# A change to a kernel

A Trainium2 kernel in Tile for eight cores. Each change is traced through the code before it is run; then its result is given, and at the end why.

## The inputs

From the reference program:

~~~python
kernel_name = 'mk_decoder_preln_d1_seqx_r4_6a5b68'
~~~

The reference program's inputs, by name, type and shape, before any split over the cores:

~~~text
x: bfloat16 [16, 256, 512]
ctx_2048: bfloat16 [16, 256, 512]
L0_attn_wq: bfloat16 [1024, 512]
L0_attn_wk: bfloat16 [256, 512]
L0_attn_wv: bfloat16 [128, 512]
L0_attn_wo: bfloat16 [512, 512]
L0_attn_lambda_q1: bfloat16 [16]
L0_attn_lambda_k1: bfloat16 [16]
L0_attn_lambda_q2: bfloat16 [16]
L0_attn_lambda_k2: bfloat16 [16]
L0_ffn_gate_w: bfloat16 [8, 512]
L0_ffn_w_gate: bfloat16 [8, 512, 352]
L0_ffn_w_up: bfloat16 [8, 512, 352]
L0_ffn_w_down: bfloat16 [8, 352, 512]
L0_ffn_sw_gate: bfloat16 [512, 1408]
L0_ffn_sw_up: bfloat16 [512, 1408]
L0_ffn_sw_down: bfloat16 [1408, 512]
L0_ffn_shared_gate_w: bfloat16 [512, 1]
~~~

## The kernel

This version passes the check below.

~~~python
import math
import numpy as np
import concourse.bass as bass
import concourse.tile as tile
from concourse import mybir
from concourse.libnrt import ArmIdentity, get_dma_mask_from_physical
F16 = mybir.dt.float16
F32 = mybir.dt.float32
BF = mybir.dt.bfloat16
ACT = mybir.ActivationFunctionType
ALU = mybir.AluOpType
U32 = mybir.dt.uint32
I32 = mybir.dt.int32
AX = mybir.AxisListType
BOUND = 60.0 * 60.0
LAMBDA_INIT = 0.8 - 0.6 * math.exp(-0.3 * 12)
def input_shard_spec():
    all8 = ("core_a", "core_b", "hbm")
    return {"x": (all8, None, None), "ctx_2048": (all8, None, None)}
def _tables():
    inv = 1.0 / 10000.0 ** (np.arange(0, 16, 2, dtype=np.float32) / 16)
    fr = np.arange(256, dtype=np.float32)[:, None] * inv[None]
    cos, sin = np.cos(fr), np.sin(fr)
    ck = np.concatenate([cos, cos], -1)
    sk = np.concatenate([-sin, sin], -1)
    tab = np.concatenate([ck * 0.25, sk * 0.25, ck, sk], -1).astype(np.float32).reshape(2, 128, 64)
    km = np.zeros((32, 128))
    qm = np.zeros((32, 128))
    for b in range(32):
        for t in range(4):
            km[b, 4 * b + t] = -(2.0 ** (-20 + 36 * t))
            qm[b, 4 * b + t] = 2.0 ** (-36 * t)
        qm[b, : 4 * b] = 2.0**36
    return np.concatenate(
        [np.eye(128), tab[0], tab[1], np.tile(km, (4, 1)), np.tile(qm, (4, 1))], -1
    ).astype(np.float32)
def _mix(*streams):
    live = [[g, n, 0] for g, n in streams]
    while live:
        s = min(live, key=lambda v: (v[2] + 1) / v[1])
        try:
            next(s[0])
            s[2] += 1
            yield
        except StopIteration:
            live.remove(s)
def _chain(*gens):
    for g in gens:
        yield from g
_PA = {}
def _core(node, logical):
    if not _PA:
        for k in range(512):
            a = ArmIdentity(k, n=512)
            _PA[a.node_id_4, a.logical] = a.pa
    return _PA[node, logical]
def kernel(tc, ins, outs):
    nc = tc.nc
    x_d, ctx_d = ins["x"], ins["ctx_2048"]
    const = nc.inline_tensor(_tables(), name="consts")
    CAP = 128
    NEXP = 8
    x1d = nc.dram_tensor("x1d", [4, 128, 512], F32)
    xgd = [nc.dram_tensor(f"xgd{b}", [NEXP * CAP + 128, 512], F16) for b in range(2)]
    ygd = [nc.dram_tensor(f"ygd{b}", [NEXP * CAP + 128, 512], BF) for b in range(2)]
    with tc.tile_pool(name="w", bufs=1) as wp, tc.tile_pool(name="s", bufs=1) as sp, tc.tile_pool(
        name="e", bufs=3
    ) as ep, tc.tile_pool(name="t", bufs=2) as tp, tc.tile_pool(name="q", bufs=4) as qp, tc.tile_pool(
        name="r3", bufs=3
    ) as rp3, tc.tile_pool(name="p2", bufs=6) as pp2, tc.tile_pool(
        name="ps", bufs=3, space=bass.MemoryType.PSUM
    ) as psS, tc.tile_pool(name="pm", bufs=2, space=bass.MemoryType.PSUM) as psM:
        x_sb = [sp.tile([128, 512], BF, name=f"x_sb{t}", tag=f"xy{t}") for t in range(4)]
        xv = x_d[:, :, :].rearrange("b (t p) f -> p (b t) f", p=128)
        for t in range(2):
            nc.sync.dma_start(out=x_sb[t][:], in_=xv[:, t, :])
        cst = tp.tile([128, 384], F32, name="cst", tag="pt")
        rope_t = wp.tile([128, 128], F32, name="rope_t")
        nc.sync.dma_start(out=cst[:, 0:128], in_=const[:, 0:128])
        nc.sync.dma_start(out=rope_t[:], in_=const[:, 128:256])
        nc.sync.dma_start(out=cst[:, 128:384], in_=const[:, 256:512])
        wnat = sp.tile([128, 15, 512], BF, name="wnat", tag="big")
        nc.sync.dma_start(out=wnat[:, 8:10], in_=ins["L0_attn_wk"][:, :].rearrange("(t p) f -> p t f", p=128))
        nc.sync.dma_start(out=wnat[:, 10:11], in_=ins["L0_attn_wv"][:, :].rearrange("(t p) f -> p t f", p=128))
        nc.sync.dma_start(out=wnat[:, 0:4], in_=ins["L0_attn_wq"][0:512, :].rearrange("(t p) f -> p t f", p=128))
        nc.sync.dma_start(out=wnat[:, 4:8], in_=ins["L0_attn_wq"][512:1024, :].rearrange("(t p) f -> p t f", p=128))
        for t in range(2, 4):
            nc.sync.dma_start(out=x_sb[t][:], in_=xv[:, t, :])
        nc.sync.dma_start(out=wnat[:, 11:15], in_=ins["L0_attn_wo"][:, :].rearrange("(t p) f -> p t f", p=128))
        ctx_sb = wp.tile([128, 4, 512], BF, name="ctx_sb")
        nc.sync.dma_start(out=ctx_sb[:], in_=ctx_d[:, :, :].rearrange("b (t p) f -> p (b t) f", p=128))
        lam = wp.tile([128, 4, 16], BF, name="lam")
        for i, n in enumerate(["q1", "k1", "q2", "k2"]):
            nc.sync.dma_start(out=lam[:, i, :], in_=ins["L0_attn_lambda_" + n][:].partition_broadcast(128))
        gw = wp.tile([8, 512], BF, name="gw")
        nc.sync.dma_start(out=gw[:], in_=ins["L0_ffn_gate_w"][:, :])
        gT = wp.tile([128, 4, 9], BF, name="gT")
        nc.sync.dma_start(out=gT[:, :, 8:9], in_=ins["L0_ffn_shared_gate_w"][:, :].rearrange("(k p) o -> p k o", p=128))
        s_g = wp.tile([128, 4, 1408], BF, name="s_g")
        s_u = wp.tile([128, 4, 1408], BF, name="s_u")
        s_d = wp.tile([128, 11, 512], BF, name="s_d")
        nc.sync.dma_start(out=s_g[:], in_=ins["L0_ffn_sw_gate"][:, :].rearrange("(k p) f -> p k f", p=128))
        nc.sync.dma_start(out=s_u[:], in_=ins["L0_ffn_sw_up"][:, :].rearrange("(k p) f -> p k f", p=128))
        nc.sync.dma_start(out=s_d[:], in_=ins["L0_ffn_sw_down"][:, :].rearrange("(k p) f -> p k f", p=128))
        zt = wp.tile([128, 512], F16, name="zt")
        nc.gpsimd.memset(zt[:], 0.0)
        for b in range(2):
            nc.sync.dma_start(
                out=xgd[b][:, :].rearrange("(a p) f -> p a f", p=128), in_=zt[:].unsqueeze(1).to_broadcast([128, NEXP + 1, 512])
            )
            nc.sync.dma_start(out=ygd[b][NEXP * CAP : NEXP * CAP + 128, :], in_=zt[:].bitcast(BF))
        def load_expert(e):
            wgu = ep.tile([128, 2, 4, 384], BF, name="wgu")
            wdn = ep.tile([128, 3, 512], BF, name="wdn")
            nc.gpsimd.memset(wgu[:, :, :, 352:384], 0.0)
            nc.sync.dma_start(out=wgu[:, 0, :, 0:352], in_=ins["L0_ffn_w_gate"][e, :, :].rearrange("(k p) f -> p k f", p=128))
            nc.sync.dma_start(out=wgu[:, 1, :, 0:352], in_=ins["L0_ffn_w_up"][e, :, :].rearrange("(k p) f -> p k f", p=128))
            nc.sync.dma_start(out=wdn[:, 0:2], in_=ins["L0_ffn_w_down"][e, 0:256, :].rearrange("(k p) f -> p k f", p=128))
            nc.sync.dma_start(out=wdn[0:96, 2], in_=ins["L0_ffn_w_down"][e, 256:352, :])
            return wgu, wdn
        idb = wp.tile([128, 128], BF, name="idb")
        idh = wp.tile([128, 128], F16, name="idh")
        km = wp.tile([128, 4, 128], BF, name="km")
        qm = wp.tile([128, 2, 128], BF, name="qm")
        nc.vector.tensor_copy(idb[:], cst[:, 0:128])
        nc.vector.tensor_copy(idh[:], cst[:, 0:128])
        nc.vector.tensor_copy(km[:], cst[:, 128:256].unsqueeze(1).to_broadcast([128, 4, 128]))
        nc.vector.tensor_copy(qm[:], cst[:, 256:384].unsqueeze(1).to_broadcast([128, 2, 128]))
        mhalf = wp.tile([128, 1], F32, name="mhalf")
        nc.vector.memset(mhalf[:], -0.5)
        onesf = wp.tile([128, 1], F32, name="onesf")
        nc.vector.memset(onesf[:], 1.0)
        onesb = wp.tile([128, 128], F16, name="onesb")
        nc.gpsimd.memset(onesb[:], 1.0)
        before = wp.tile([128, 128], F16, name="before")
        nc.gpsimd.affine_select(
            out=before[:], in_=onesb[:], pattern=[[1, 128]], compare_op=ALU.is_gt, fill=0.0, base=0, channel_multiplier=-1
        )
        iota8 = wp.tile([128, 8], F32, name="iota8")
        base8 = wp.tile([128, 8], F32, name="base8")
        nc.gpsimd.iota(iota8[:], pattern=[[1, 8]], base=0, channel_multiplier=0, allow_small_or_imprecise_dtypes=True)
        nc.gpsimd.iota(base8[:], pattern=[[CAP, 8]], base=0, channel_multiplier=0, allow_small_or_imprecise_dtypes=True)
        hsel = wp.tile([128, 4], BF, name="hsel")
        nc.gpsimd.memset(hsel[:], 0.0)
        for j in range(4):
            nc.gpsimd.memset(hsel[32 * j : 32 * j + 32, j : j + 1], 1.0)
        flag = wp.tile([128, 8], F32, name="flag")
        nc.vector.memset(flag[:], 0.0)
        kmax = wp.tile([4, 4], F32, name="kmax")
        lp = wp.tile([128, 2, 16], F32, name="lp")
        l12 = wp.tile([128, 2], F32, name="l12")
        nlam = wp.tile([128, 1], F32, name="nlam")
        def lambdas():
            nc.vector.tensor_tensor(lp[:], lam[:, 0:4:2, :], lam[:, 1:4:2, :], op=ALU.mult)
            nc.vector.tensor_reduce(l12[:], lp[:], axis=AX.X, op=ALU.add)
            nc.scalar.activation(l12[:], l12[:], ACT.Exp)
            nc.vector.tensor_tensor(nlam[:], l12[:, 1:2], l12[:, 0:1], op=ALU.subtract)
            nc.vector.tensor_scalar(nlam[:], nlam[:], -LAMBDA_INIT, 1.0 - LAMBDA_INIT, op0=ALU.add, op1=ALU.mult)
        def layernorm(dst, src, scale=1.0):
            st = tp.tile([128, 6], F32, name="st")
            mv = tp.tile([128, 2], F32, name="mv")
            rs = tp.tile([128, 1], F32, name="rs")
            nc.vector.bn_stats(st[:], src)
            nc.vector.bn_aggr(mv[:], st[:])
            nc.gpsimd.tensor_scalar(rs[:], mv[:, 1:2], 1e-5, None, op0=ALU.add)
            nc.gpsimd.tensor_tensor(rs[:], rs[:], mhalf[:], op=ALU.pow)
            if scale != 1.0:
                nc.gpsimd.tensor_scalar(rs[:], rs[:], scale, None, op0=ALU.mult)
            nc.vector.tensor_scalar(dst, src, mv[:, 0:1], rs[:], op0=ALU.subtract, op1=ALU.mult)
        def transpose_tok(dstT, src, tt):
            p = psM.tile([128, 4, 128], F16, name="pm")
            for k in range(4):
                nc.tensor.transpose(p[:, k, :], src[:, k * 128 : (k + 1) * 128], idh[:])
            nc.scalar.copy(dstT[:, :, tt * 128 : (tt + 1) * 128], p[:])
        wT = wp.tile([128, 4, 1408], BF, name="wT")
        woT = wp.tile([128, 4, 512], BF, name="woT")
        def tr_w(dst, t0, n, col0):
            for k in range(4):
                p = psM.tile([128, 512], BF, name="pm")
                for j in range(n):
                    nc.tensor.transpose(p[:, j * 128 : (j + 1) * 128], wnat[:, t0 + j, k * 128 : (k + 1) * 128], idb[:])
                o = dst[:, k, col0 : col0 + n * 128]
                if k % 2:
                    nc.scalar.copy(o, p[:, : n * 128])
                else:
                    nc.vector.tensor_copy(o, p[:, : n * 128])
        x1 = [sp.tile([128, 512], F32, name=f"x1_{t}") for t in range(4)]
        class Attention:
            def __init__(self, b):
                self.b = b
                self.qT = {}
            def cs(self, qt, i):
                return rope_t[:, qt * 64 + i * 16 : qt * 64 + i * 16 + 16]
            def rope(self, ps, nh, c, s):
                t1 = rp3.tile([128, nh, 16], F16, name="rt1", tag="rt")
                t2 = rp3.tile([128, nh, 2, 8], F16, name="rt2", tag="rt")
                pv = ps.rearrange("p (h d) -> p h d", d=16)
                pr = ps.rearrange("p (h a d) -> p h a d", a=2, d=8)
                nc.vector.tensor_tensor(t1[:], pv, c.unsqueeze(1).to_broadcast([128, nh, 16]), op=ALU.mult)
                for a in range(2):
                    nc.vector.tensor_tensor(
                        t2[:, :, a, :], pr[:, :, 1 - a, :],
                        s[:, a * 8 : a * 8 + 8].unsqueeze(1).to_broadcast([128, nh, 8]), op=ALU.mult,
                    )
                return t1, t2[:].rearrange("p h a d -> p h (a d)")
            def q_proj(self, i):
                qpad = self.qpad[i] = sp.tile([128, 2, 8, 4, 32], F16, name=f"qpad{i}")
                nc.gpsimd.memset(qpad[:], 0.0)
                for qt in range(2):
                    ps = psM.tile([128, 512], F32, name="pm")
                    for k in range(4):
                        nc.tensor.matmul(ps[:], self.xnT[:, k, qt * 128 : qt * 128 + 128], wT[:, k, i * 512 : i * 512 + 512], start=k == 0, stop=k == 3)
                    t1, t2 = self.rope(ps[:], 32, self.cs(qt, 0), self.cs(qt, 1))
                    for kvb in range(2):
                        o = qpad[:, qt, kvb * 4 : kvb * 4 + 4, :, 0:16].rearrange("p r j d -> p j r d")
                        a1 = t1[:, kvb * 16 : kvb * 16 + 16, :].rearrange("p (j r) d -> p j r d", r=4)
                        a2 = t2[:, kvb * 16 : kvb * 16 + 16, :].rearrange("p (j r) d -> p j r d", r=4)
                        nc.gpsimd.tensor_tensor(o, a1, a2, op=ALU.add)
                    yield
            def prologue(self):
                b = self.b
                self.xnT = rp3.tile([128, 4, 256], F16, name="xnT", tag="xT")
                self.qpad = {}
                kpad = sp.tile([128, 2, 4, 4, 32], F16, name="kpad")
                self.kT = tp.tile([128, 4, 256], F16, name="kT")
                self.vaug = tp.tile([128, 2, 8, 17], F16, name="vaug")
                nc.gpsimd.memset(kpad[:], 0.0)
                nc.gpsimd.memset(kpad[:, :, :, :, 16:17], 1.0)
                nc.gpsimd.memset(self.vaug[:, :, :, 16:17], 1.0)
                for qt in range(2):
                    xn = tp.tile([128, 512], F16, name="xn")
                    layernorm(xn[:], x_sb[b * 2 + qt][:])
                    transpose_tok(self.xnT, xn, qt)
                    yield
                if b == 0:
                    tr_w(wT, 8, 3, 1024)
                    tr_w(wT, 0, 4, 0)
                    tr_w(wT, 4, 4, 512)
                for qt in range(2):
                    ps = psM.tile([128, 512], F32, name="pm")
                    for k in range(4):
                        nc.tensor.matmul(ps[:, 0:384], self.xnT[:, k, qt * 128 : qt * 128 + 128], wT[:, k, 1024:1408], start=k == 0, stop=k == 3)
                    t1, t2 = self.rope(ps[:, 0:256], 16, self.cs(qt, 2), self.cs(qt, 3))
                    nc.gpsimd.tensor_tensor(
                        kpad[:, qt, :, :, 0:16].rearrange("p a j d -> p (a j) d"), t1[:], t2, op=ALU.add
                    )
                    nc.scalar.copy(self.vaug[:, qt, :, 0:16], ps[:, 256:384].rearrange("p (h d) -> p h d", d=16))
                    yield
                for qt in range(2):
                    p = psM.tile([128, 4, 128], F16, name="pm")
                    for a in range(4):
                        nc.tensor.transpose(p[:, a, :], kpad[:, qt, a].rearrange("p j d -> p (j d)"), idh[:])
                    nc.scalar.copy(self.kT[:, :, qt * 128 : qt * 128 + 128], p[:])
                    yield
                yield from self.q_proj(0)
            def q_transpose(self, s0):
                i, kvb = s0
                if s0 not in self.qT:
                    self.qT[s0] = qp.tile([128, 4, 256], F16, name="qT")
                for qt in range(2):
                    p = psM.tile([128, 4, 128], F16, name="pm")
                    for g in range(4):
                        nc.tensor.transpose(p[:, g, :], self.qpad[i][:, qt, kvb * 4 + g].rearrange("p j d -> p (j d)"), idh[:])
                    nc.scalar.copy(self.qT[s0][:, :, qt * 128 : qt * 128 + 128], p[:])
                    yield
            def pass1(self, s0):
                i, kvb = s0
                kb = i * 2 + kvb
                yield from self.q_transpose(s0)
                qT = self.qT[s0]
                for qt in range(2):
                    nk = 128 * (qt + 1)
                    gpb = 512 // nk
                    for g0 in range(0, 4, gpb):
                        for jp in range(2):
                            ps = psS.tile([128, 2, gpb, nk], F32, name="pss")
                            for j2 in range(2):
                                j = jp * 2 + j2
                                nc.tensor.matmul(
                                    ps[:, j2, :, nk - 128 : nk], qm[32 * j : 32 * j + 32, 0, :], km[32 * j : 32 * j + 32, 0:gpb, :],
                                    start=True, stop=False, tile_position=(32 * j, 0), skip_group_check=True,
                                )
                            for gg in range(gpb):
                                for j2 in range(2):
                                    j = jp * 2 + j2
                                    nc.tensor.matmul(
                                        ps[:, j2, gg, :], qT[32 * j : 32 * j + 32, g0 + gg, qt * 128 : qt * 128 + 128],
                                        self.kT[32 * j : 32 * j + 32, kb, 0:nk],
                                        start=False, stop=True, tile_position=(32 * j, 0), skip_group_check=True,
                                    )
                            nc.vector.tensor_reduce(
                                self.qpad[i][:, qt, kvb * 4 + g0 : kvb * 4 + g0 + gpb, jp * 2 : jp * 2 + 2, 16:17].rearrange("p g j o -> p j (g o)"),
                                ps[:], axis=AX.X, op=ALU.max, negate=True,
                            )
                            yield
                yield from self.q_transpose(s0)
            def pass2(self, s0):
                i, kvb = s0
                kb = i * 2 + kvb
                on = self.on_t[kvb]
                qT = self.qT[s0]
                for rp in range(2):
                    pts = []
                    for r2 in range(2):
                        rr = rp * 2 + r2
                        pt = tp.tile([128, 4, 384], F16, name="pt")
                        pts.append(pt)
                        for jp in range(2):
                            ps = psS.tile([128, 2, 512], F32, name="pss")
                            for j2 in range(2):
                                j = jp * 2 + j2
                                nc.tensor.matmul(
                                    ps[:, j2, 0:384].rearrange("p (t q) -> p t q", q=128)[:, 0:3:2, :],
                                    km[32 * j : 32 * j + 32, 0, :], qm[32 * j : 32 * j + 32],
                                    start=True, stop=False, tile_position=(32 * j, 0), skip_group_check=True,
                                )
                            for lo, hi, kc in ((256, 384, 128), (0, 256, 0)):
                                for j2 in range(2):
                                    j = jp * 2 + j2
                                    nc.tensor.matmul(
                                        ps[:, j2, lo:hi], self.kT[32 * j : 32 * j + 32, kb, kc : kc + 128], qT[32 * j : 32 * j + 32, rr, kc:256],
                                        start=False, stop=True, tile_position=(32 * j, 0), skip_group_check=True,
                                    )
                            nc.scalar.activation(pt[:, jp * 2 : jp * 2 + 2, :], ps[:, :, 0:384], ACT.Exp)
                            yield
                    av = psM.tile([128, 2, 4, 2, 17], F32, name="pm")
                    for r2 in range(2):
                        pt = pts[r2]
                        for j in range(4):
                            kv = kvb * 4 + j
                            nc.tensor.matmul(av[:, 0, j, r2, :], pt[:, j, 0:128], self.vaug[:, 0, kv, :], start=True, stop=True)
                            nc.tensor.matmul(av[:, 1, j, r2, :], pt[:, j, 128:256], self.vaug[:, 0, kv, :], start=True, stop=False)
                            nc.tensor.matmul(av[:, 1, j, r2, :], pt[:, j, 256:384], self.vaug[:, 1, kv, :], start=False, stop=True)
                    avf = av[:].rearrange("p t j r d -> p (t j r) d")
                    rc = tp.tile([128, 16], F32, name="rc")
                    nc.vector.reciprocal(rc[:], avf[:, :, 16])
                    nc.vector.tensor_scalar(rc[:], rc[:], (1.0 - LAMBDA_INIT) if i == 0 else nlam[:], None, op0=ALU.mult)
                    nc.vector.tensor_tensor(
                        on[:, i, rp], avf[:, :, 0:16], rc[:].unsqueeze(2).to_broadcast([128, 16, 16]), op=ALU.mult,
                    )
                    yield
                if i == 1:
                    for qt in range(2):
                        for rp in range(2):
                            a = [on[:, ii, rp, qt * 8 : qt * 8 + 8, :].rearrange("p (j r) d -> p j r d", r=2) for ii in range(2)]
                            nc.gpsimd.tensor_tensor(
                                self.o_tok[qt][:, kvb * 256 : kvb * 256 + 256].rearrange("p (j r d) -> p j r d", r=4, d=16)[:, :, rp * 2 : rp * 2 + 2, :],
                                a[0], a[1], op=ALU.add,
                            )
            def body(self):
                b = self.b
                self.o_tok = [tp.tile([128, 512], F16, name=f"o_tok{qt}") for qt in range(2)]
                self.on_t = [tp.tile([128, 2, 2, 16, 16], F16, name="on") for kvb in range(2)]
                st = [(0, 0), (0, 1), (1, 0), (1, 1)]
                yield from self.pass1(st[0])
                yield from _mix((self.pass2(st[0]), 10), (_chain(self.q_proj(1), self.pass1(st[1])), 12))
                yield from _mix((self.pass2(st[1]), 10), (self.pass1(st[2]), 10))
                yield from _mix((self.pass2(st[2]), 10), (self.pass1(st[3]), 10))
                yield from self.pass2(st[3])
                if b == 0:
                    tr_w(woT, 11, 4, 0)
                oT = rp3.tile([128, 4, 256], F16, name="oT", tag="xT")
                for qt in range(2):
                    transpose_tok(oT, self.o_tok[qt], qt)
                yield
                for qt in range(2):
                    ps = psM.tile([128, 512], F32, name="pm")
                    for k in range(4):
                        nc.tensor.matmul(ps[:], oT[:, k, qt * 128 : qt * 128 + 128], woT[:, k, :], start=k == 0, stop=k == 3)
                    nc.vector.tensor_tensor(x1[b * 2 + qt][:], ps[:], x_sb[b * 2 + qt][:], op=ALU.add)
                    nc.sync.dma_start(out=x1d[b * 2 + qt, :, :], in_=x1[b * 2 + qt][:])
                    yield
        def ctx_norms(tt):
            sq = tp.tile([128, 512], BF, name="sq")
            nc.gpsimd.tensor_tensor(sq[:], ctx_sb[:, tt, :], ctx_sb[:, tt, :], op=ALU.mult)
            p = psM.tile([4, 512], F32, name="pm")
            nc.tensor.matmul(p[:], hsel[:], sq[:], start=True, stop=True)
            nc.vector.tensor_reduce(kmax[:, tt : tt + 1], p[:], axis=AX.X, op=ALU.max)
        def cross_prep(tt):
            xn2 = tp.tile([128, 512], F16, name="xn2", tag="xn")
            layernorm(xn2[:], x1[tt][:], 32.0**-0.5)
            vT = tp.tile([128, 4, 4, 33], BF, name="vT")
            nc.gpsimd.memset(vT[:, :, :, 32:33], 1.0)
            p = psM.tile([128, 4, 4, 32], BF, name="pm")
            for nt in range(4):
                nc.tensor.transpose(p[:, nt].rearrange("p j c -> p (j c)"), ctx_sb[:, tt, nt * 128 : nt * 128 + 128], idb[:])
            nc.scalar.copy(vT[:, :, :, 0:32], p[:])
            return xn2, vT
        def cross_attention(tt, safe=False):
            xn2, vT = cross_prep(tt)
            yield
            if safe:
                mm = tp.tile([128, 4, 4, 32], F16, name="mm", tag="sq")
                nc.gpsimd.memset(mm[:], 0.0)
                for jp in range(2):
                    for mt in range(4):
                        ps = psS.tile([128, 2, 512], F32, name="pss")
                        for j2 in range(2):
                            j = jp * 2 + j2
                            nc.tensor.matmul(
                                ps[:, j2, :], xn2[32 * j : 32 * j + 32, mt * 128 : mt * 128 + 128], ctx_sb[32 * j : 32 * j + 32, tt, :],
                                start=True, stop=True, tile_position=(32 * j, 0),
                            )
                        nc.vector.tensor_reduce(
                            mm[:, mt, jp * 2 : jp * 2 + 2, 0:1].rearrange("p j o -> p (j o)"), ps[:], axis=AX.X, op=ALU.max, negate=True
                        )
                p = psM.tile([128, 4, 128], F16, name="pm")
                for mt in range(4):
                    nc.tensor.transpose(p[:, mt, :], mm[:, mt].rearrange("p j c -> p (j c)"), idh[:])
                mrow = tp.tile([128, 4, 128], F16, name="mrow", tag="a")
                nc.scalar.copy(mrow[:], p[:])
            else:
                sq = tp.tile([128, 512], BF, name="sq")
                nc.gpsimd.tensor_tensor(sq[:], xn2[:], xn2[:], op=ALU.mult)
                p = psM.tile([4, 512], F32, name="pm")
                nc.tensor.matmul(p[:], hsel[:], sq[:], start=True, stop=True)
                qmax = tp.tile([4, 1], F32, name="qmax")
                nc.vector.tensor_reduce(qmax[:], p[:], axis=AX.X, op=ALU.max)
                nc.vector.tensor_scalar(flag[0:4, tt : tt + 1], qmax[:], kmax[:, tt : tt + 1], BOUND, op0=ALU.mult, op1=ALU.is_ge)
            retT = tp.tile([128, 4, 128], F16, name="retT")
            for jp in range(2):
                p2s = []
                for nt in range(4):
                    p2 = pp2.tile([128, 2, 512], BF, name="p2")
                    p2s.append(p2)
                    ps = psS.tile([128, 2, 512], F32, name="pss")
                    if safe:
                        for j2 in range(2):
                            j = jp * 2 + j2
                            nc.tensor.matmul(
                                ps[:, j2, :], onesb[32 * j : 32 * j + 32, :], mrow[32 * j : 32 * j + 32].rearrange("p a c -> p (a c)"),
                                start=True, stop=False, tile_position=(32 * j, 0),
                            )
                    for j2 in range(2):
                        j = jp * 2 + j2
                        nc.tensor.matmul(
                            ps[:, j2, :], ctx_sb[32 * j : 32 * j + 32, tt, nt * 128 : nt * 128 + 128], xn2[32 * j : 32 * j + 32, :],
                            start=not safe, stop=True, tile_position=(32 * j, 0),
                        )
                    nc.scalar.activation(p2[:], ps[:], ACT.Exp)
                    yield
                av = psM.tile([128, 4, 2, 33], F32, name="pm")
                for j2 in range(2):
                    for mt in range(4):
                        for nt in range(4):
                            nc.tensor.matmul(
                                av[:, mt, j2, :], p2s[nt][:, j2, mt * 128 : mt * 128 + 128], vT[:, nt, jp * 2 + j2, :], start=nt == 0, stop=nt == 3
                            )
                rc = tp.tile([128, 4, 2], F32, name="rc2")
                nc.vector.reciprocal(rc[:], av[:, :, :, 32])
                nc.vector.tensor_tensor(
                    retT[:, :, jp * 64 : jp * 64 + 64].rearrange("p m (j c) -> p m j c", j=2), av[:, :, :, 0:32],
                    rc[:].unsqueeze(3).to_broadcast([128, 4, 2, 32]), op=ALU.mult,
                )
                yield
            p = psM.tile([128, 512], F16, name="pm")
            for mt in range(4):
                nc.tensor.transpose(p[:, mt * 128 : mt * 128 + 128], retT[:, mt, :], idh[:])
            nc.vector.tensor_tensor(x1[tt][:], x1[tt][:], p[:], op=ALU.add)
            yield
        class Ffn:
            def __init__(self, b):
                self.b = b
                self.w12 = sp.tile([128, 2, 2], F32, name=f"w12_{b}")
                self.sg = sp.tile([128, 2], F32, name=f"sg_{b}")
                self.slot = sp.tile([128, 2, 2], U32, name=f"slot_{b}")
                self.oh = sp.tile([128, 2, 2, 8], F32, name=f"oh_{b}")
            def route(self, sparse=True):
                b = self.b
                xn3T = self.xn3T = rp3.tile([128, 4, 256], F16, name="xn3T", tag="xT")
                xn3 = [sp.tile([128, 512], F16, name=f"xn3_{t2}") for t2 in range(2)]
                sel = tp.tile([128, 2, 8], F16, name="sel")
                oh, w12 = self.oh, self.w12
                for t2 in range(2):
                    layernorm(xn3[t2][:], x1[b * 2 + t2][:])
                    transpose_tok(xn3T, xn3[t2], t2)
                    ps = psM.tile([128, 9], F32, name="pm")
                    for k in range(4):
                        nc.tensor.matmul(ps[:], xn3T[:, k, t2 * 128 : t2 * 128 + 128], gT[:, k, :], start=k == 0, stop=k == 3)
                    lg = tp.tile([128, 9], F32, name="lg")
                    nc.vector.tensor_copy(lg[:], ps[:])
                    yield
                    m8 = tp.tile([128, 8], F32, name="m8")
                    nc.vector.max(m8[:], lg[:, 0:8])
                    mi = tp.tile([128, 8], U32, name="mi")
                    nc.vector.max_index(mi[:], m8[:], lg[:, 0:8])
                    mf = tp.tile([128, 2], F32, name="mf")
                    nc.vector.tensor_copy(mf[:], mi[:, 0:2])
                    nc.vector.tensor_tensor(
                        oh[:, t2], iota8[:].unsqueeze(1).to_broadcast([128, 2, 8]), mf[:].unsqueeze(2).to_broadcast([128, 2, 8]), op=ALU.is_equal
                    )
                    nc.vector.tensor_tensor(sel[:, t2], oh[:, t2, 0], oh[:, t2, 1], op=ALU.add)
                    d = tp.tile([128, 2], F32, name="d")
                    nc.vector.tensor_tensor(d[:], m8[:, 0:2], m8[:, 1::-1], op=ALU.subtract)
                    nc.scalar.activation(d[:], d[:], ACT.Tanh, scale=0.5)
                    nc.vector.tensor_scalar(w12[:, t2], d[:], 1.0, 0.25, op0=ALU.add, op1=ALU.mult)
                    g = tp.tile([128, 1], F32, name="g")
                    nc.scalar.activation(g[:], lg[:, 8:9], ACT.Tanh, scale=0.5)
                    nc.vector.tensor_scalar(self.sg[:, t2 : t2 + 1], g[:], 1.0, 0.25, op0=ALU.add, op1=ALU.mult)
                    yield
                if not sparse:
                    return
                for t2 in range(2):
                    ps = psM.tile([128, 8], F32, name="pm")
                    nc.tensor.matmul(ps[:], before[:], sel[:, t2], start=True, stop=t2 == 0)
                    if t2:
                        nc.tensor.matmul(ps[:], onesb[:], sel[:, 0], start=False, stop=True)
                    off = tp.tile([128, 8], F32, name="off")
                    nc.vector.tensor_tensor(off[:], ps[:], base8[:], op=ALU.add)
                    pr = tp.tile([128, 2, 8], F32, name="pr")
                    nc.vector.tensor_tensor(pr[:], oh[:, t2], off[:].unsqueeze(1).to_broadcast([128, 2, 8]), op=ALU.mult)
                    sl = tp.tile([128, 2], F32, name="sl")
                    nc.vector.tensor_reduce(sl[:], pr[:], axis=AX.X, op=ALU.add)
                    nc.vector.tensor_copy(self.slot[:, t2], sl[:])
                    for k in range(2):
                        nc.gpsimd.indirect_dma_start(
                            out=xgd[b][:, :], out_offset=bass.IndirectOffsetOnAxis(ap=self.slot[:, t2, k : k + 1], axis=0),
                            in_=xn3[t2][:], in_offset=None,
                        )
                    if t2 == 1:
                        tot = tp.tile([128, 8], F32, name="tot")
                        nc.vector.tensor_tensor(tot[:], ps[:], sel[:, 1], op=ALU.add)
                        mx = tp.tile([128, 1], F32, name="mx")
                        nc.vector.tensor_reduce(mx[:], tot[:], axis=AX.X, op=ALU.max)
                        nc.vector.tensor_scalar(flag[:, 4 + b : 5 + b], mx[:], CAP + 0.5, None, op0=ALU.is_ge)
                    yield
                xg = sp.tile([128, NEXP, 512], F16, name="xg", tag="big")
                self.xg = xg
                for h in range(2):
                    nc.sync.dma_start(
                        out=xg[:, 4 * h : 4 * h + 4, :], in_=xgd[b][h * 4 * CAP : (h + 1) * 4 * CAP, :].rearrange("(e p) f -> p e f", p=128)
                    )
                yield
            def act(self, ps, n, dst):
                th = tp.tile([128, 512], F32, name="th")
                nc.scalar.activation(th[:, :n], ps[:, 0, :n], ACT.Tanh, scale=0.5)
                a = tp.tile([128, 512], BF, name="a")
                nc.vector.scalar_tensor_tensor(a[:, :n], th[:, :n], 1.0, ps[:, 0, :n], op0=ALU.add, op1=ALU.mult)
                nc.vector.tensor_tensor(dst, a[:, :n], ps[:, 1, :n], op=ALU.mult)
            def shared(self):
                b = self.b
                hs = sp.tile([128, 11, 256], BF, name="hs")
                for t0 in range(0, 11, 2):
                    n = min(2, 11 - t0)
                    ps = psS.tile([128, 2, 512], F32, name="pss")
                    for w, sw in enumerate((s_g, s_u)):
                        for j in range(n):
                            for k in range(4):
                                nc.tensor.matmul(
                                    ps[:, w, j * 256 : j * 256 + 256], sw[:, k, (t0 + j) * 128 : (t0 + j) * 128 + 128], self.xn3T[:, k, :],
                                    start=k == 0, stop=k == 3,
                                )
                    self.act(ps, n * 256, hs[:, t0 : t0 + n, :].rearrange("p a c -> p (a c)"))
                    yield
                for t2 in range(2):
                    x = x1[b * 2 + t2]
                    acc = psM.tile([128, 512], F32, name="pm")
                    for t in range(11):
                        nc.tensor.matmul(acc[:], hs[:, t, t2 * 128 : t2 * 128 + 128], s_d[:, t, :], start=t == 0, stop=t == 10)
                    nc.vector.scalar_tensor_tensor(x[:], acc[:], self.sg[:, t2 : t2 + 1], x[:], op0=ALU.mult, op1=ALU.add)
                    yield
            def experts(self, order):
                b = self.b
                for e in order:
                    if e not in held:
                        held[e] = load_expert(e)
                    wgu, wdn = held[e]
                    p = psM.tile([128, 4, 128], F16, name="pm")
                    for k in range(4):
                        nc.tensor.transpose(p[:, k, :], self.xg[:, e, k * 128 : (k + 1) * 128], idh[:])
                    xgT = rp3.tile([128, 4, 128], F16, name="xgT")
                    nc.scalar.copy(xgT[:], p[:])
                    ps = psS.tile([128, 2, 512], F32, name="pss")
                    for w in range(2):
                        for t in range(3):
                            for k in range(4):
                                nc.tensor.matmul(
                                    ps[:, w, t * 128 : t * 128 + 128], wgu[:, w, k, t * 128 : t * 128 + 128], xgT[:, k, :], start=k == 0, stop=k == 3
                                )
                    h = rp3.tile([128, 3, 128], BF, name="h")
                    self.act(ps, 384, h[:].rearrange("p a c -> p (a c)"))
                    yield
                    acc = psM.tile([128, 512], F32, name="pm")
                    for t in range(3):
                        cols = 128 if t < 2 else 96
                        nc.tensor.matmul(acc[:], h[:cols, t, :], wdn[:cols, t, :], start=t == 0, stop=t == 2)
                    yo = rp3.tile([128, 512], BF, name="yo")
                    nc.scalar.copy(yo[:], acc[:])
                    nc.sync.dma_start(out=ygd[b][e * CAP : (e + 1) * CAP, :], in_=yo[:])
                    yield
            def final(self):
                b = self.b
                for t2 in range(2):
                    x = x1[b * 2 + t2]
                    r = [tp.tile([128, 512], BF, name=f"r{k}") for k in range(2)]
                    for k in range(2):
                        nc.gpsimd.indirect_dma_start(
                            out=r[k][:], out_offset=None, in_=ygd[b][:, :],
                            in_offset=bass.IndirectOffsetOnAxis(ap=self.slot[:, t2, k : k + 1], axis=0),
                        )
                    nc.vector.scalar_tensor_tensor(x[:], r[0][:], self.w12[:, t2, 0:1], x[:], op0=ALU.mult, op1=ALU.add)
                    nc.vector.scalar_tensor_tensor(ys[b * 2 + t2][:], r[1][:], self.w12[:, t2, 1:2], x[:], op0=ALU.mult, op1=ALU.add)
                    yield
            def dense(self):
                b = self.b
                cw = tp.tile([128, 2, 8], F32, name="cw")
                for t2 in range(2):
                    nc.vector.tensor_scalar(cw[:, t2], self.oh[:, t2, 0], self.w12[:, t2, 0:1], None, op0=ALU.mult)
                    nc.vector.scalar_tensor_tensor(cw[:, t2], self.oh[:, t2, 1], self.w12[:, t2, 1:2], cw[:, t2], op0=ALU.mult, op1=ALU.add)
                for e in range(8):
                    wgu, wdn = load_expert(e)
                    hh = [rp3.tile([128, 256], BF, name="h") for t in range(3)]
                    for t in range(3):
                        ps = psS.tile([128, 2, 512], F32, name="pss")
                        for w in range(2):
                            for k in range(4):
                                nc.tensor.matmul(
                                    ps[:, w, 0:256], wgu[:, w, k, t * 128 : t * 128 + 128], self.xn3T[:, k, :], start=k == 0, stop=k == 3
                                )
                        self.act(ps, 256, hh[t][:])
                    for t2 in range(2):
                        x = x1[b * 2 + t2]
                        acc = psM.tile([128, 512], F32, name="pm")
                        for t in range(3):
                            cols = 128 if t < 2 else 96
                            nc.tensor.matmul(acc[:], hh[t][:cols, t2 * 128 : t2 * 128 + 128], wdn[:cols, t, :], start=t == 0, stop=t == 2)
                        nc.vector.scalar_tensor_tensor(
                            x[:] if e < 7 else ys[b * 2 + t2][:], acc[:], cw[:, t2, e : e + 1], x[:], op0=ALU.mult, op1=ALU.add
                        )
                yield
        held = {}
        def run(g):
            for _ in g:
                pass
        A = [Attention(0), Attention(1)]
        run(A[0].prologue())
        lambdas()
        run(_mix((A[0].body(), 58), (A[1].prologue(), 30)))
        p = psM.tile([128, 4, 8], BF, name="pm")
        for k in range(4):
            nc.tensor.transpose(p[:, k, :], gw[:, k * 128 : (k + 1) * 128], idb[0:8, 0:8])
        nc.vector.tensor_copy(gT[:, :, 0:8], p[:])
        for tt in range(4):
            ctx_norms(tt)
        F = [Ffn(0), Ffn(1)]
        ys = [sp.tile([128, 512], BF, name=f"y{t}", tag=f"xy{t}") for t in range(4)]
        run(
            _mix(
                (_chain(A[1].body(), cross_attention(2), cross_attention(3), F[1].route()), 91),
                (_chain(cross_attention(0), cross_attention(1), F[0].route(), F[0].shared(), F[0].experts(range(8)), F[0].final()), 61),
            )
        )
        for e in range(5):
            held.pop(e)
        run(_chain(F[1].shared(), F[1].experts(range(7, -1, -1)), F[1].final()))
        fs = wp.tile([128, 1], F32, name="fs")
        nc.vector.tensor_reduce(fs[:], flag[:], axis=AX.X, op=ALU.add)
        pf = psM.tile([1, 1], F32, name="pm")
        nc.tensor.matmul(pf[:], fs[:], onesf[:], start=True, stop=True)
        fi = wp.tile([1, 1], I32, name="fi")
        nc.vector.tensor_copy(fi[:], pf[:])
        rv = nc.values_load(fi[0:1, 0:1], min_val=0, max_val=1024)
        with tc.If(rv > 0):
            for tt in range(4):
                nc.sync.dma_start(out=x1[tt][:], in_=x1d[tt, :, :])
                run(cross_attention(tt, safe=True))
            for b in range(2):
                run(_chain(F[b].route(sparse=False), F[b].shared(), F[b].dense()))
        land = [nc.dram_tensor(f"land{t}", [8, 128, 512], BF) for t in range(4)]
        ov = outs[0][:, :, :].rearrange("(r b) (t p) f -> p r (b t) f", b=2, p=128)
        inc = 0
        for lg in range(1, 8):
            inc += bin(get_dma_mask_from_physical(_core(0, lg).phys, _core(0, 0).phys)).count("1")
        with tc.collective(replica_groups=[list(range(8))], shared_outs=[l[:, :, :] for l in land], sems=4) as cc:
            for t in range(4):
                for arm in tc.SwitchCoreId([mybir.EngineType.Pool, mybir.EngineType.SP], n=512):
                    rank = arm.logical % 8
                    if rank == 0:
                        if t == 0:
                            cc.wait_entry_barrier(synchronizes=[l[:, :, :] for l in land])
                        nc.sync.dma_start(out=ov[:, 0, t, :], in_=ys[t][:])
                        cc.wait_inc(cc.sems[t], inc, acquire=[land[t][:, :, :]])
                        nc.sync.dma_start(out=ov[:, 1:8, t, :], in_=land[t][1:8].rearrange("r p f -> p r f"))
                    else:
                        to = _core(arm.node_id_4, arm.logical - rank)
                        cc.remote_dma(
                            land[t][rank], ys[t][:], remote_sem=cc.sems[t], pid=to.pnc, routing_id=to.rid,
                            dma_engine_mask=get_dma_mask_from_physical(arm.pa.phys, to.phys),
                        )
~~~

## The check

Each version is built for the chip and then run in the instruction-level simulator with its race detector on. The run must end, and the outputs must be finite and agree with the reference within bounds. A version can fail by a data race, a semaphore race, a deadlock, NaN or inf, wrong values, a read of memory that it has not written, or a refusal by the build. The simulator fills memory that was never written with NaN and refuses most reads of bytes that still belong to an earlier tile. Tile gives a tile its slot at its first write; tiles of one tag take their slots in the order in which the code first writes them, while other ready work may be reordered; a deadlock over slots is found when the kernel is built.

## Change 1, to the kernel above

~~~diff
--- before.py
+++ after.py
@@ -253,6 +253,7 @@
                     nc.scalar.copy(self.kT[:, :, qt * 128 : qt * 128 + 128], p[:])
                     yield
                 yield from self.q_proj(0)
+                self.start()
             def q_transpose(self, s0):
                 i, kvb = s0
                 if s0 not in self.qT:
@@ -347,16 +348,11 @@
                                 self.o_tok[qt][:, kvb * 256 : kvb * 256 + 256].rearrange("p (j r d) -> p j r d", r=4, d=16)[:, :, rp * 2 : rp * 2 + 2, :],
                                 a[0], a[1], op=ALU.add,
                             )
-            def body(self):
-                b = self.b
+            def start(self):
                 self.o_tok = [tp.tile([128, 512], F16, name=f"o_tok{qt}") for qt in range(2)]
                 self.on_t = [tp.tile([128, 2, 2, 16, 16], F16, name="on") for kvb in range(2)]
-                st = [(0, 0), (0, 1), (1, 0), (1, 1)]
-                yield from self.pass1(st[0])
-                yield from _mix((self.pass2(st[0]), 10), (_chain(self.q_proj(1), self.pass1(st[1])), 12))
-                yield from _mix((self.pass2(st[1]), 10), (self.pass1(st[2]), 10))
-                yield from _mix((self.pass2(st[2]), 10), (self.pass1(st[3]), 10))
-                yield from self.pass2(st[3])
+            def epilogue(self):
+                b = self.b
                 if b == 0:
                     tr_w(woT, 11, 4, 0)
                 oT = rp3.tile([128, 4, 256], F16, name="oT", tag="xT")
@@ -561,10 +557,10 @@
                     yield
             def experts(self, order):
                 b = self.b
-                for e in order:
+                def up(e):
                     if e not in held:
                         held[e] = load_expert(e)
-                    wgu, wdn = held[e]
+                    wgu = held[e][0]
                     p = psM.tile([128, 4, 128], F16, name="pm")
                     for k in range(4):
                         nc.tensor.transpose(p[:, k, :], self.xg[:, e, k * 128 : (k + 1) * 128], idh[:])
@@ -579,7 +575,9 @@
                                 )
                     h = rp3.tile([128, 3, 128], BF, name="h")
                     self.act(ps, 384, h[:].rearrange("p a c -> p (a c)"))
-                    yield
+                    return h
+                def down(e, h):
+                    wdn = held[e][1]
                     acc = psM.tile([128, 512], F32, name="pm")
                     for t in range(3):
                         cols = 128 if t < 2 else 96
@@ -587,7 +585,16 @@
                     yo = rp3.tile([128, 512], BF, name="yo")
                     nc.scalar.copy(yo[:], acc[:])
                     nc.sync.dma_start(out=ygd[b][e * CAP : (e + 1) * CAP, :], in_=yo[:])
-                    yield
+                prev = None
+                for e in order:
+                    h = up(e)
+                    yield
+                    if prev is not None:
+                        down(*prev)
+                        yield
+                    prev = e, h
+                down(*prev)
+                yield
             def final(self):
                 b = self.b
                 for t2 in range(2):
@@ -633,20 +640,30 @@
             for _ in g:
                 pass
         A = [Attention(0), Attention(1)]
+        F = [Ffn(0), Ffn(1)]
+        st = [(0, 0), (0, 1), (1, 0), (1, 1)]
+        def setup():
+            p = psM.tile([128, 4, 8], BF, name="pm")
+            for k in range(4):
+                nc.tensor.transpose(p[:, k, :], gw[:, k * 128 : (k + 1) * 128], idb[0:8, 0:8])
+            nc.vector.tensor_copy(gT[:, :, 0:8], p[:])
+            for tt in range(4):
+                ctx_norms(tt)
+                yield
         run(A[0].prologue())
         lambdas()
-        run(_mix((A[0].body(), 58), (A[1].prologue(), 30)))
-        p = psM.tile([128, 4, 8], BF, name="pm")
-        for k in range(4):
-            nc.tensor.transpose(p[:, k, :], gw[:, k * 128 : (k + 1) * 128], idb[0:8, 0:8])
-        nc.vector.tensor_copy(gT[:, :, 0:8], p[:])
-        for tt in range(4):
-            ctx_norms(tt)
-        F = [Ffn(0), Ffn(1)]
+        run(_chain(A[0].pass1(st[0]), A[0].pass1(st[1])))
+        run(
+            _mix(
+                (_chain(*[A[0].pass2(t) for t in st], A[0].epilogue()), 44),
+                (_chain(A[0].q_proj(1), A[0].pass1(st[2]), A[0].pass1(st[3]), A[1].prologue(), setup(), A[1].pass1(st[0]), A[1].pass1(st[1])), 56),
+            )
+        )
         ys = [sp.tile([128, 512], BF, name=f"y{t}", tag=f"xy{t}") for t in range(4)]
         run(
             _mix(
-                (_chain(A[1].body(), cross_attention(2), cross_attention(3), F[1].route()), 91),
+                (_chain(*[A[1].pass2(t) for t in st], A[1].epilogue(), cross_attention(2), cross_attention(3), F[1].route()), 71),
+                (_chain(A[1].q_proj(1), A[1].pass1(st[2]), A[1].pass1(st[3])), 35),
                 (_chain(cross_attention(0), cross_attention(1), F[0].route(), F[0].shared(), F[0].experts(range(8)), F[0].final()), 61),
             )
         )
~~~

### Trace

1. Hunks in order.
 - `prologue` gains `self.start()`, which makes the `o_tok` and `on` handles (pool `t`, 2 slots per tag).
 - `body` is split into `start` and `epilogue`; its schedule moves out.
 - `experts` becomes `up`/`down` with `down` one expert late (tags `h`, `yo`, `wgu`, `wdn`, `pm`, `pss`).
 - The driver makes `F` and `st` earlier, wraps the gate transposes and `ctx_norms` in `setup()`, runs A[0]'s first two `pass1` alone, then mixes with weights 44/56, then 71/35/61.

2. Tick counts. `pass1`: `q_transpose` 2, then qt=0 (nk=128, gpb=4) 2, qt=1 (nk=256, gpb=2) 4, then `q_transpose` 2, so 10. `pass2`: per rp 4+1, so 10. `q_proj` 2, `prologue` 8, `setup` 4, `epilogue` 3. The first mix has 43 ticks against 2+20+8+4+20=54, under weights 44/56.

3. First mix: is each `qT` finished before its `pass2`? A[0] (0,0) and (0,1) finish beforehand. (1,0) finishes at next 12, key 12/56=0.21, and its `pass2` starts at 21/44=0.48. (1,1) finishes at 22/56=0.39 and is used at 31/44=0.70. Both are in order.

4. Does the fifth `qT` starve? `qp` has 4 slots. A[1]'s (0,0) is first written at next 35, key 0.625, when stream 1 has emitted 27 nexts; A[0]'s `pass2((0,0))` ended at 10. A[1]'s (0,1) comes at 45/56=0.80, after 20/44. Releases precede the new writes in the code, so no slot cycle arises.

5. `qpad0` and `qpad1` have one slot each. A[1]'s `q_proj(0)` follows A[0]'s `pass1` of (0,0) and (0,1), the only readers of A[0]'s qpad0. A[1]'s `q_proj(1)` runs in the second mix, after A[0]'s `pass1((1,1))`. `kT` and `vaug` have 2 slots for two batches. `kpad` is free after A[0]'s prologue.

6. Tag `xT` (3 slots): A[0].xnT, A[1].xnT, then A[0].oT. A[1].prologue starts at 23/56=0.41 and oT at 41/44=0.93. F[0].xn3T (about 25/61) can take A[0].xnT's slot, last read by `q_proj(1)` in the first mix. A[1].oT comes at 41/71, after A[1].`q_proj(1)` at 2/35. F[1].xn3T can follow with oT or xnT space already released. This closes.

7. Second mix, same question for A[1]. (0,0) and (0,1) were completed in the first mix. Stream 2 is `q_proj(1)` (nexts 1, 2) and `pass1((1,0))` (3 to 12): first transposes 3 and 4, maxima 5 to 10, second transposes 11 and 12.
 Stream 1 begins `pass2((1,0))` at next 21, key 21/71=0.2958. Stream 2 has by then made 10 nexts (10/35=0.2857); next 11 has key 0.3143. So nexts 21 and 22 (0.2958, 0.3099) read `qT` before `yield from self.q_transpose(s0)` puts the negated maxima in. Nexts 23 and 24 (0.3239, 0.3380) see qt0 rewritten and qt1 not; next 12 comes at 0.3429.

8. (1,1): `pass1` is nexts 13 to 22, with second transposes at 21/35=0.60. `pass2((1,1))` is nexts 31 to 40, keys 0.437 to 0.563. It runs entirely on the first transposes. Does the handle exist? `self.qT[s0]` is made at next 13 (0.371), and both halves are written by 14/35=0.40, so there is no missing key and no unwritten read. The later rewrite is an ordinary WAR that Tile orders.

9. What do those reads yield? `nc.gpsimd.memset(qpad[:], 0.0)` leaves column 16 at zero, so `kpad[...,16:17]`=1 adds 0: the score lacks its shift by the row maximum. Exp of it goes to `pt`, F16.
 Is the shift constant for each query? One (rr, jp) step emits both key blocks, `((256, 384, 128), (0, 256, 0))`, without a yield, so both blocks of a query see the same qT version. The denominator is column 16 of `av` from the same `pt`, and `rc` divides it out. The shift cancels.
 The mask is separate: `qm`/`km` add at least -2^16 on later keys and about -2^-20 on the diagonal, so masked terms still go to 0.

10. When would the missing shift hurt? F16 ends at 65504, so a score must exceed about 11.09 to overflow, or every visible score of a row must fall below about -17 to zero the sum. q and k come from layernormed x (unit variance over 512) and the projection weights, with 0.25 on q over 16 dims. At weight scale 1/sqrt(512) the score deviation is about 1 with extremes near 6 or 7; at 0.02 it is smaller still. Exp of 7 is about 1100, well in range. The weight draw is not printed, so this remains the exposed point.

11. `experts`: two `h` tiles are live against 3 slots. For F[0], load(e) reuses expert e-3, whose `down` was emitted after up(e-2). For F[1] the order is up7, up6, down7, up5, down6, up4, down5. Loading 4 finds 7's tiles finished. Even were 5's slot taken, `wdn` of 4 would wait on down5, which needs only wdn of 5 and `h`; up4 needs only `wgu`, already read by up5. No cycle. `final` still follows the last `down`, and its gather from `ygd` follows the traced writes.

12. Remaining shared tiles. `on` and `o_tok` of A[1] are first written in the second mix, after A[0]'s readers. `big`: wnat is last read in A[0].epilogue, before F[0].xg; F[1].xg comes at about 74/71, after F[0].experts (ends near 55/61). `p2` (6 slots): cross(0) and cross(1) end at 24/61=0.39 and cross(2) starts near 44/71=0.62, so two sets of four never interleave. `ys[2]` and `ys[3]` follow A[1].epilogue's reads of `x_sb`. No PSUM tile is held over a yield.

13. Weighing: the real departure is that A[1]'s third and fourth `pass2` use scores without, or partly without, the maximum. The reads are written and ordered, and `rc` from the same `pt` cancels the shift, so only very large scores would produce inf. Nothing else forms a cycle or race. The forecast is a pass, with inf as the main alternative; the riskiest access is `qT` in `pass2((1,1))`, closed by `nc.vector.reciprocal(rc[:], avf[:, :, 16])`.

Verdict before the run: it passes the check (chance of passing: 71 in 100).

### Result

The version produced NaN or inf.

~~~text
concourse.bass_interp.WorkerFailure: Worker process crashed during simulation: 1 (exit code 1), 2 (exit code 1), 3 (exit code 1), 4 (exit code 1), 5 (exit code 1), 6 (exit code 1), 7 (exit code 1), 8 (exit code 1)
Worker 1 raised bass_rust.NonfiniteError: the PE array's copy of I-2228's weights has 1575 nonfinite elements, 9.613037109375%
(The other workers' errors are in this exception's `raised`, and on stderr.)
~~~

## Trying a fix

Steps 7 and 8 find the early `qT` reads and step 10 their exposure: weight 35. The message's 1575 nonfinite elements are 9.613037109375% of 128×128, the shape of a `pt` block as `av` weights; I-2228 is likely one. Both `pass1` must finish first, so the weight must exceed 50.4.

~~~diff
--- before.py
+++ after.py
@@ -664,5 +664,5 @@
             _mix(
                 (_chain(*[A[1].pass2(t) for t in st], A[1].epilogue(), cross_attention(2), cross_attention(3), F[1].route()), 71),
-                (_chain(A[1].q_proj(1), A[1].pass1(st[2]), A[1].pass1(st[3])), 35),
+                (_chain(A[1].q_proj(1), A[1].pass1(st[2]), A[1].pass1(st[3])), 56),
                 (_chain(cross_attention(0), cross_attention(1), F[0].route(), F[0].shared(), F[0].experts(range(8)), F[0].final()), 61),
             )
~~~

With 56, `pass1((1,0))` ends at 12/56=0.214 before 21/71=0.296, and `pass1((1,1))` at 22/56=0.393 before 31/71=0.437, so both `pass2` read shifted scores. A[1] needs four `qT` tiles, all slots free of A[0]. The other two streams keep their relative order, and no tile is added. What remains is a fault in the late `down` or a different origin of I-2228; both look unlikely. Chance of passing: 88 in 100.

The patched version passed the check.

The pass confirms that pacing the second stream faster removes the nonfinite values. It does not identify I-2228, and the patched version was not run on a chip. The patch cures the fault by emitting the maxima before their readers; it gives up only the slower spread of those `pass1` steps. The order still rests on weights, as it does in the first mix with 44/56, where the counts already hold.

## Why change 1 failed

The deciding rule is maximum before exponential: `ACT.Exp` may write F16 only after the second `q_transpose` has put the negated maxima into `qT`. It comes from the code's own two-pass design and the F16 range. Tile orders accesses as emitted, so it faithfully kept the wrong order.

Before the change, `body` protected these lines. Each inner `_mix` ran to exhaustion, and `pass2` of a pair was emitted only after the step that held its `pass1`.

A chip would be harmed too: it runs the same emitted order, and F16 cannot hold these values, whether they become inf or are clipped. Not run.

The trace in hindsight. Steps 7 and 8 found the fault with correct counts. Step 10 named the exposed point and then discounted it: "At weight scale 1/sqrt(512) the score deviation is about 1 with extremes near 6 or 7". That scale is printed nowhere, yet the bound of 11.09 was judged against it. The nonfinite weights fit scores well beyond that guess.

Step 13 then leaned on `rc`, and on `nc.vector.reciprocal(rc[:], avf[:, :, 16])` as the closing line. Dividing cancels a shift only while every `pt` and the sum stay finite; an inf in both gives inf times zero. Step 9 is right that each query sees one version of `qT`, but its "The shift cancels" holds only under that condition, with a sum that is not zero.

The printed code gave the warning: `pass1` exists to compute `op=ALU.max, negate=True` and rerun `q_transpose`, and `BOUND` with the `safe` path guards cross attention against large scores. Self-attention has no such fallback behind `pass1`: the `tc.If(rv > 0)` branch reloads `x1d`, written after the fault. Neither the slots and tags nor the late `down` had to change in the patched version, which passed.

To carry over. When a producer and consumer of one tile sit in separate streams of a paced mix, compare the key of the producer's last write with the key of the consumer's first read, since Tile orders accesses only as emitted. A later division does not make a skipped softmax maximum harmless in F16 unless the scores are known to keep every exponential finite and the sum above zero.
